# Top-MLP work moved into per-group slots behind the reductions, with a double-buffered z_sb, merged sum transposes and a halved reduced count

A Trainium2 kernel in raw Bass, reviewed for correctness before it was run.

## The reference

~~~python
import numpy as np
import jax
import jax.numpy as jnp
def _softmax(x, axis=-1):
    return jax.nn.softmax(x, axis=axis)
def _gelu(x):
    return jax.nn.gelu(x, approximate=True)
def _silu(x):
    return jax.nn.silu(x)
def _sigmoid(x):
    return jax.nn.sigmoid(x)
def _layernorm(x, axis=-1, eps=1e-05):
    m = jnp.mean(x, axis=axis, keepdims=True)
    v = jnp.var(x, axis=axis, keepdims=True)
    return (x - m) / jnp.sqrt(v + eps)
def _scatter_add(tgt, idx, src, axis=0):
    return tgt.at[idx].add(src)
def _segment_sum(src, seg, n):
    return jax.ops.segment_sum(src, seg, n)
kernel_name = 'mk_dlrm_tower_d1_rec_r8_782db6'
def setup_inputs(seed: int=0):
    np.random.seed(seed)
    _w = jnp.asarray
    def _rec_inputs():
        import jax
        import jax.numpy as jnp
        _tk = jax.random.key(seed)
        dense_ctx = jax.random.normal(jax.random.fold_in(_tk, 190), (2048, 16), jnp.float32)
        ids = jnp.stack([jax.random.randint(jax.random.fold_in(_tk, 200 + f), (2048,), 0, v, jnp.int32) for f, v in enumerate([125000, 1000, 1000, 1250, 12500, 1000, 1250, 12500, 1250, 1000, 12500, 1250, 125000, 125000, 12500, 12500, 1000, 12500, 1000, 1250, 1000, 12500, 12500, 1250, 1000, 1250, 1000, 1000, 1000, 1250, 1000, 1250])], axis=1)
        tbl_0 = 0.05 * jax.random.normal(jax.random.fold_in(_tk, 500 + 0), (125000, 64), jnp.float32)
        tbl_1 = 0.05 * jax.random.normal(jax.random.fold_in(_tk, 500 + 1), (1000, 64), jnp.float32)
        tbl_2 = 0.05 * jax.random.normal(jax.random.fold_in(_tk, 500 + 2), (1000, 64), jnp.float32)
        tbl_3 = 0.05 * jax.random.normal(jax.random.fold_in(_tk, 500 + 3), (1250, 64), jnp.float32)
        tbl_4 = 0.05 * jax.random.normal(jax.random.fold_in(_tk, 500 + 4), (12500, 64), jnp.float32)
        tbl_5 = 0.05 * jax.random.normal(jax.random.fold_in(_tk, 500 + 5), (1000, 64), jnp.float32)
        tbl_6 = 0.05 * jax.random.normal(jax.random.fold_in(_tk, 500 + 6), (1250, 64), jnp.float32)
        tbl_7 = 0.05 * jax.random.normal(jax.random.fold_in(_tk, 500 + 7), (12500, 64), jnp.float32)
        tbl_8 = 0.05 * jax.random.normal(jax.random.fold_in(_tk, 500 + 8), (1250, 64), jnp.float32)
        tbl_9 = 0.05 * jax.random.normal(jax.random.fold_in(_tk, 500 + 9), (1000, 64), jnp.float32)
        tbl_10 = 0.05 * jax.random.normal(jax.random.fold_in(_tk, 500 + 10), (12500, 64), jnp.float32)
        tbl_11 = 0.05 * jax.random.normal(jax.random.fold_in(_tk, 500 + 11), (1250, 64), jnp.float32)
        tbl_12 = 0.05 * jax.random.normal(jax.random.fold_in(_tk, 500 + 12), (125000, 64), jnp.float32)
        tbl_13 = 0.05 * jax.random.normal(jax.random.fold_in(_tk, 500 + 13), (125000, 64), jnp.float32)
        tbl_14 = 0.05 * jax.random.normal(jax.random.fold_in(_tk, 500 + 14), (12500, 64), jnp.float32)
        tbl_15 = 0.05 * jax.random.normal(jax.random.fold_in(_tk, 500 + 15), (12500, 64), jnp.float32)
        tbl_16 = 0.05 * jax.random.normal(jax.random.fold_in(_tk, 500 + 16), (1000, 64), jnp.float32)
        tbl_17 = 0.05 * jax.random.normal(jax.random.fold_in(_tk, 500 + 17), (12500, 64), jnp.float32)
        tbl_18 = 0.05 * jax.random.normal(jax.random.fold_in(_tk, 500 + 18), (1000, 64), jnp.float32)
        tbl_19 = 0.05 * jax.random.normal(jax.random.fold_in(_tk, 500 + 19), (1250, 64), jnp.float32)
        tbl_20 = 0.05 * jax.random.normal(jax.random.fold_in(_tk, 500 + 20), (1000, 64), jnp.float32)
        tbl_21 = 0.05 * jax.random.normal(jax.random.fold_in(_tk, 500 + 21), (12500, 64), jnp.float32)
        tbl_22 = 0.05 * jax.random.normal(jax.random.fold_in(_tk, 500 + 22), (12500, 64), jnp.float32)
        tbl_23 = 0.05 * jax.random.normal(jax.random.fold_in(_tk, 500 + 23), (1250, 64), jnp.float32)
        tbl_24 = 0.05 * jax.random.normal(jax.random.fold_in(_tk, 500 + 24), (1000, 64), jnp.float32)
        tbl_25 = 0.05 * jax.random.normal(jax.random.fold_in(_tk, 500 + 25), (1250, 64), jnp.float32)
        tbl_26 = 0.05 * jax.random.normal(jax.random.fold_in(_tk, 500 + 26), (1000, 64), jnp.float32)
        tbl_27 = 0.05 * jax.random.normal(jax.random.fold_in(_tk, 500 + 27), (1000, 64), jnp.float32)
        tbl_28 = 0.05 * jax.random.normal(jax.random.fold_in(_tk, 500 + 28), (1000, 64), jnp.float32)
        tbl_29 = 0.05 * jax.random.normal(jax.random.fold_in(_tk, 500 + 29), (1250, 64), jnp.float32)
        tbl_30 = 0.05 * jax.random.normal(jax.random.fold_in(_tk, 500 + 30), (1000, 64), jnp.float32)
        tbl_31 = 0.05 * jax.random.normal(jax.random.fold_in(_tk, 500 + 31), (1250, 64), jnp.float32)
        _rk = jax.random.fold_in(_tk, 7)
        W_top1 = 0.0428746 * jax.random.normal(jax.random.fold_in(_tk, 801), (544, 512), jnp.float32)
        W_top2 = 0.0441942 * jax.random.normal(jax.random.fold_in(_tk, 802), (512, 256), jnp.float32)
        W_top3 = 0.0625 * jax.random.normal(jax.random.fold_in(_tk, 803), (256, 1), jnp.float32)
        b_top1 = jnp.zeros((512,), jnp.float32)
        b_top2 = jnp.zeros((256,), jnp.float32)
        return (dense_ctx, ids, tbl_0, tbl_1, tbl_2, tbl_3, tbl_4, tbl_5, tbl_6, tbl_7, tbl_8, tbl_9, tbl_10, tbl_11, tbl_12, tbl_13, tbl_14, tbl_15, tbl_16, tbl_17, tbl_18, tbl_19, tbl_20, tbl_21, tbl_22, tbl_23, tbl_24, tbl_25, tbl_26, tbl_27, tbl_28, tbl_29, tbl_30, tbl_31, W_top1, b_top1, W_top2, b_top2, W_top3)
    dense_ctx, ids, tbl_0, tbl_1, tbl_2, tbl_3, tbl_4, tbl_5, tbl_6, tbl_7, tbl_8, tbl_9, tbl_10, tbl_11, tbl_12, tbl_13, tbl_14, tbl_15, tbl_16, tbl_17, tbl_18, tbl_19, tbl_20, tbl_21, tbl_22, tbl_23, tbl_24, tbl_25, tbl_26, tbl_27, tbl_28, tbl_29, tbl_30, tbl_31, W_top1, b_top1, W_top2, b_top2, W_top3 = _rec_inputs()
    def _L0_rec_setup():
        import jax, jax.numpy as jnp
        import numpy as np
        B, F, D = (512, 32, 64)
        II, JJ = np.triu_indices(F, k=1)
        P = II.shape[0]
        key = jax.random.key(seed)
        kx, kk = jax.random.split(key)
        x = jax.random.normal(kx, (B, F, D), dtype=jnp.float32)
        kernels = jax.random.normal(kk, (P, D, D), dtype=jnp.float32) * 0.001
        return {'x': x, 'kernels': kernels}
    _L0_rec_all = _L0_rec_setup()
    _L0_rec_in = {k: v for k, v in _L0_rec_all.items() if k in ('kernels',)}
    del _L0_rec_all
    return {'dense_ctx': dense_ctx, 'ids': ids, 'tbl_0': tbl_0, 'tbl_1': tbl_1, 'tbl_2': tbl_2, 'tbl_3': tbl_3, 'tbl_4': tbl_4, 'tbl_5': tbl_5, 'tbl_6': tbl_6, 'tbl_7': tbl_7, 'tbl_8': tbl_8, 'tbl_9': tbl_9, 'tbl_10': tbl_10, 'tbl_11': tbl_11, 'tbl_12': tbl_12, 'tbl_13': tbl_13, 'tbl_14': tbl_14, 'tbl_15': tbl_15, 'tbl_16': tbl_16, 'tbl_17': tbl_17, 'tbl_18': tbl_18, 'tbl_19': tbl_19, 'tbl_20': tbl_20, 'tbl_21': tbl_21, 'tbl_22': tbl_22, 'tbl_23': tbl_23, 'tbl_24': tbl_24, 'tbl_25': tbl_25, 'tbl_26': tbl_26, 'tbl_27': tbl_27, 'tbl_28': tbl_28, 'tbl_29': tbl_29, 'tbl_30': tbl_30, 'tbl_31': tbl_31, 'W_top1': W_top1, 'b_top1': b_top1, 'W_top2': W_top2, 'b_top2': b_top2, 'W_top3': W_top3, 'L0_rec_kernels': _L0_rec_in['kernels']}
def reference(dense_ctx, ids, tbl_0, tbl_1, tbl_2, tbl_3, tbl_4, tbl_5, tbl_6, tbl_7, tbl_8, tbl_9, tbl_10, tbl_11, tbl_12, tbl_13, tbl_14, tbl_15, tbl_16, tbl_17, tbl_18, tbl_19, tbl_20, tbl_21, tbl_22, tbl_23, tbl_24, tbl_25, tbl_26, tbl_27, tbl_28, tbl_29, tbl_30, tbl_31, W_top1, b_top1, W_top2, b_top2, W_top3, L0_rec_kernels):
    import jax
    import jax.numpy as jnp
    def _L0_rec_ref(x, kernels):
        import jax, jax.numpy as jnp
        import numpy as np
        B, F, D = (512, 32, 64)
        II, JJ = np.triu_indices(F, k=1)
        P = II.shape[0]
        z = jnp.sum(x, axis=-1)
        xi = x[:, II, :]
        xj = x[:, JJ, :]
        outer = jnp.einsum('bpd,pde,bpe->bp', xi, kernels, xj)
        return jnp.concatenate([z, outer], axis=1)
    e = jnp.stack([tbl_0[ids[:, 0]], tbl_1[ids[:, 1]], tbl_2[ids[:, 2]], tbl_3[ids[:, 3]], tbl_4[ids[:, 4]], tbl_5[ids[:, 5]], tbl_6[ids[:, 6]], tbl_7[ids[:, 7]], tbl_8[ids[:, 8]], tbl_9[ids[:, 9]], tbl_10[ids[:, 10]], tbl_11[ids[:, 11]], tbl_12[ids[:, 12]], tbl_13[ids[:, 13]], tbl_14[ids[:, 14]], tbl_15[ids[:, 15]], tbl_16[ids[:, 16]], tbl_17[ids[:, 17]], tbl_18[ids[:, 18]], tbl_19[ids[:, 19]], tbl_20[ids[:, 20]], tbl_21[ids[:, 21]], tbl_22[ids[:, 22]], tbl_23[ids[:, 23]], tbl_24[ids[:, 24]], tbl_25[ids[:, 25]], tbl_26[ids[:, 26]], tbl_27[ids[:, 27]], tbl_28[ids[:, 28]], tbl_29[ids[:, 29]], tbl_30[ids[:, 30]], tbl_31[ids[:, 31]]], axis=1)
    z = _L0_rec_ref(e, L0_rec_kernels)
    z = z.reshape(z.shape[0], -1)
    h = jnp.concatenate([z, dense_ctx], axis=1)
    h = jnp.maximum(h @ W_top1 + b_top1, 0.0)
    h = jnp.maximum(h @ W_top2 + b_top2, 0.0)
    y = h @ W_top3
    return y
_drawn_inputs = setup_inputs
def setup_inputs(seed=0):
    import zlib
    import numpy as np
    out = dict(_drawn_inputs(seed))
    spreads = {'b_top1': (0.0, 0.1), 'b_top2': (0.0, 0.1)}
    factors = {'L0_rec_kernels': 64.0}
    for name, (base, spread) in spreads.items():
        noise = np.random.default_rng([zlib.crc32(name.encode()), seed]).standard_normal(out[name].shape)
        drawn = base * np.exp(spread * noise) if base else spread * noise
        out[name] = jnp.asarray(drawn.astype(out[name].dtype))
    for name, factor in factors.items():
        out[name] = (out[name] * factor).astype(out[name].dtype)
    return out
~~~

## The kernel before

This version passed the check below.

~~~python
from contextlib import ExitStack
import concourse.bass as bass
from concourse import mybir
B, F, D = 2048, 32, 64
DENSE, H1, H2 = 16, 512, 256
P = 128
NQ = 8
QB = B // NQ
TILES = QB // P
STAGES = F // 2
GATHERS = 2 * TILES
GR = STAGES
XR = 2 * STAGES
IN_FLIGHT = 4
PR = 8
BR = 3
MR = 3
COLS = 4
def pair_index(i, j):
    return i * F - i * (i + 1) // 2 + j - i - 1
TURNED = [(1, 0), (1, 1), (1, 2), (2, 0), (2, 1), (2, 2), (3, 10), (3, 11)]
NT = len(TURNED) * TILES
EVEN = []
_rest = []
for _a in range(STAGES):
    for _m in range(_a):
        if (_a // COLS, _m) not in TURNED:
            _rest.append((_a, _a, _m, _m))
        if len(_rest) == 2:
            EVEN.append(sorted(_rest, key=lambda e: e[2]))
            _rest = []
    if _a % COLS == COLS - 1:
        EVEN.append([(_b - 1, _b, _b - 1, _b) for _b in (_a - 2, _a)])
NE = len(EVEN)
GROUP = 4
NG = NE // GROUP
NS = NE + NT
FIRST = [min(s for s, e in enumerate(EVEN) if any(a in d for d in e)) for a in range(STAGES)]
TURNED_AFTER = [8 + 49 * _i // 20 for _i in range(NT)]
STEPS = []
for _s in range(NE):
    STEPS.append(("even", _s))
    STEPS += [("turned", _i) for _i, _at in enumerate(TURNED_AFTER) if _at == _s]
STEP_OF = {e: s for s, e in enumerate(STEPS)}
K_AT = {}
_n = 0
for _what, _i in STEPS:
    if _what == "even":
        K_AT[_what, _i] = _n
        _n += 2
    elif _i % TILES == 0:
        K_AT[_what, _i // TILES] = _n
        _n += COLS
NK = _n
LAST_TURNED = {c: max(STEP_OF["turned", i] for i in range(NT) if TURNED[i // TILES][0] == c) for c, _ in TURNED}
QUADS_OF_BLOCK = 16
GROUPS_OF_BLOCK = QUADS_OF_BLOCK // GROUP
NB = NG // GROUPS_OF_BLOCK
ZTURNED, ZSHORT = NB, NB + 1
NZ = NB + 2
SUM_ROWS = F
ZLAST = SUM_ROWS + DENSE
K_LOADS = [4, 4, 8] + [16] * 7
K_OF = [n for n, size in enumerate(K_LOADS) for _ in range(size)]
STAGES_AT_ONCE = [1] + [2] * (NQ - 1)
AHEAD = {}
for _a in range(STAGES):
    AHEAD.setdefault((0, max(0, FIRST[_a] - 1)), []).append(("x", 0, _a))
AHEAD.setdefault((0, NE - 2), []).append(("s", 0, 0))
for _q in range(1, NQ):
    AHEAD.setdefault((_q, 4), []).append(("t", _q - 1, 0))
    for _n in range(H1 // P // 2):
        AHEAD.setdefault((_q, 8 + 4 * _n), []).append(("h1", _q - 1, _n))
    AHEAD.setdefault((_q, 17), []).append(("h2", _q - 1, 0))
    AHEAD.setdefault((_q, 23), []).append(("y", _q - 1, 0))
    for _a in range(0, STAGES, 2):
        _s = NE * (_q - 1) + min(39 + 16 * _a // 5, NE + FIRST[_a] - 3)
        AHEAD.setdefault(divmod(_s, NE), []).append(("x", _q, _a))
    AHEAD.setdefault((_q, 43), []).append(("s", _q, 0))
ORDER = [e for q in range(NQ) for s in range(NE) for e in AHEAD.get((q, s), [])] + [("t", NQ - 1, 0)]
PLACE = {e: n for n, e in enumerate(ORDER)}
SUM_BEHIND = (2, 3)
KEEP_Z = {GROUP * (GROUPS_OF_BLOCK * b + 1) - 1: b - 1 for b in range(1, NB)}
KEEP_LAST_Z = GROUP - 1
def dlrm_tower(nc, ids, tables, kmat, dense_t, w1, b1, w2, b2, w3, out):
    fp32, i32 = mybir.dt.float32, mybir.dt.int32
    ALU = mybir.AluOpType
    ACT = mybir.ActivationFunctionType
    AX = mybir.AxisListType
    ctx = ExitStack()
    with ctx:
        def sb(name, shape, dt=fp32):
            return ctx.enter_context(nc.sbuf_tensor(name, shape, dt))
        def pb(name, shape, dt=fp32):
            return ctx.enter_context(nc.psum_tensor(name, shape, dt))
        def sem(name):
            return ctx.enter_context(nc.semaphore(name))
        k_sb = sb("k_sb", [P, NK, P])
        x_t = sb("x_t", [P, XR, QB])
        gathered = sb("gathered", [P, TILES, GR, 2 * D])
        x_half = sb("x_half", [P, 2, D // 2])
        x_fold = sb("x_fold", [P, GR, TILES, 2, D // 4])
        prod = sb("prod", [P, PR, 2, 2 * QB])
        turned = sb("turned", [P, BR, 2, COLS * P])
        z_turned = sb("z_turned", [P, TILES, P])
        z_sb = sb("z_sb", [P, NZ, QB])
        z_nat = sb("z_nat", [P, 2, TILES, SUM_ROWS])
        w1_sb = sb("w1_sb", [P, NZ, H1])
        w2_sb = sb("w2_sb", [P, H1 // P, H2])
        h1_sb = sb("h1_sb", [P, H1 // P, QB])
        h2_sb = sb("h2_sb", [P, H2 // P, QB])
        y_sb = sb("y_sb", [1, QB])
        idx = sb("idx", [P, NQ * STAGES * GATHERS], i32)
        ident = sb("ident", [P, P])
        sel = sb("sel", [P, 62])
        b1_sb = sb("b1_sb", [P, H1 // P])
        b2_sb = sb("b2_sb", [P, H2 // P])
        w3_sb = sb("w3_sb", [P, H2 // P])
        m_ps = pb("m_ps", [P, MR, 2, 512])
        acc = pb("acc", [P, 512])
        tr = pb("tr", [P, 2, 256])
        zeroed = sem("zeroed")
        consts_ready = sem("consts_ready")
        sel_zeroed = sem("sel_zeroed")
        idx_loaded = sem("idx_loaded")
        k_loaded = [sem(f"k_loaded{n}") for n in range(len(K_LOADS))]
        small_loaded = sem("small_loaded")
        weights_loaded = sem("weights_loaded")
        dense_loaded = sem("dense_loaded")
        gather_landed = [sem(f"gather_landed{r}") for r in range(IN_FLIGHT)]
        tr_filled = sem("tr_filled")
        tr_kept = sem("tr_kept")
        step_done = sem("step_done")
        prod_ready = sem("prod_ready")
        reduced = sem("reduced")
        x_halved = sem("x_halved")
        x_folded = sem("x_folded")
        x_summed = sem("x_summed")
        turned_summed = sem("turned_summed")
        z_kept = sem("z_kept")
        h1_summed = sem("h1_summed")
        h1_ready = sem("h1_ready")
        h2_summed = sem("h2_summed")
        h2_ready = sem("h2_ready")
        y_summed = sem("y_summed")
        y_ready = sem("y_ready")
        y_stored = sem("y_stored")
        LAST = NQ - 1
        def place(what, q, n):
            return PLACE[what, q, n] + 1
        def place_of_stage(q, a):
            return place("x", q, a - a % STAGES_AT_ONCE[q])
        def slot(q, a):
            return (q * STAGES + a) % XR
        block = ctx.enter_context(nc.Block())
        @block.gpsimd
        def _(pool):
            nc.gpsimd.memset(ident[:], 0.0).then_inc(zeroed, 1)
            pool.wait_ge(zeroed, 1)
            nc.gpsimd.affine_select(out=ident[:], in_=ident[:], compare_op=ALU.not_equal, fill=1.0,
                                    base=0, pattern=[[-1, P]], channel_multiplier=1).then_inc(consts_ready, 1)
            pool.wait_ge(idx_loaded, 16)
            def halve(k):
                G, n = divmod(k, GATHERS)
                t, f = divmod(n, 2)
                at = gathered[:, t, G % GR, f * D:(f + 1) * D]
                pool.wait_ge(gather_landed[k % IN_FLIGHT], (k // IN_FLIGHT + 1) * 16)
                if k > 1:
                    pool.wait_ge(x_folded, k - 1)
                nc.gpsimd.tensor_tensor(x_half[:, k % 2, :], at[:, 0:D // 2], at[:, D // 2:D], ALU.add).then_inc(x_halved, 1)
            def fold(k):
                G, n = divmod(k, GATHERS)
                t, f = divmod(n, 2)
                pool.wait_ge(x_halved, k + 1)
                if n == 0 and G >= GR:
                    pool.wait_ge(x_summed, G - GR + 1)
                nc.gpsimd.tensor_tensor(x_fold[:, G % GR, t, f, :], x_half[:, k % 2, 0:D // 4],
                                        x_half[:, k % 2, D // 4:D // 2], ALU.add).then_inc(x_folded, 1)
            for k in range(NQ * STAGES * GATHERS):
                G, n = divmod(k, GATHERS)
                q, a = divmod(G, STAGES)
                t, f = divmod(n, 2)
                if k >= IN_FLIGHT:
                    halve(k - IN_FLIGHT)
                if k > IN_FLIGHT:
                    fold(k - IN_FLIGHT - 1)
                if n == 0 and G >= GR:
                    pool.wait_ge(tr_filled, place_of_stage(q - 1, a))
                    pool.wait_ge(x_halved, (G - GR + 1) * GATHERS)
                    if a // COLS in LAST_TURNED:
                        pool.wait_ge(prod_ready, (q - 1) * NS + LAST_TURNED[a // COLS] + 1)
                nc.gpsimd.indirect_dma_start(
                    out=gathered[:, t, G % GR, f * D:(f + 1) * D], out_offset=None, in_=tables[2 * (STAGES - 1 - a) + f],
                    in_offset=bass.IndirectOffsetOnAxis(ap=idx[:, k:k + 1], axis=0),
                ).then_inc(gather_landed[k % IN_FLIGHT], 16)
            for k in range(NQ * STAGES * GATHERS - IN_FLIGHT, NQ * STAGES * GATHERS):
                halve(k)
                fold(k - 1)
            fold(NQ * STAGES * GATHERS - 1)
        @block.sync
        def _(sp):
            sp.dma_start(idx[:], ids).then_inc(idx_loaded, 16)
            at = 0
            for n, size in enumerate(K_LOADS):
                sp.dma_start(k_sb[:, at:at + size, :], kmat[:, at * P:(at + size) * P].rearrange("p (d n) -> p d n", n=P)).then_inc(k_loaded[n], 16)
                at += size
            sp.dma_start(b1_sb[:], b1).then_inc(small_loaded, 16)
            sp.dma_start(b2_sb[:], b2).then_inc(small_loaded, 16)
            sp.dma_start(w3_sb[:], w3).then_inc(small_loaded, 16)
            sp.dma_start(w1_sb[:], w1.rearrange("(k p) n -> p k n", p=P)).then_inc(weights_loaded, 16)
            sp.dma_start(w2_sb[:], w2.rearrange("(k p) n -> p k n", p=P)).then_inc(weights_loaded, 16)
            for q in range(NQ):
                if q:
                    sp.wait_ge(tr_kept, place("h1", q - 1, 1))
                sp.dma_start(z_sb[SUM_ROWS:ZLAST, ZSHORT, :], dense_t[:, q * QB:(q + 1) * QB]).then_inc(dense_loaded, 16)
                if q:
                    sp.wait_ge(tr_kept, place("y", q - 1, 0))
                    sp.dma_start(out[:, (q - 1) * QB:q * QB], y_sb[:]).then_inc(y_stored, 16)
            sp.wait_ge(y_ready, 1)
            sp.dma_start(out[:, LAST * QB:NQ * QB], y_sb[:]).then_inc(y_stored, 16)
            sp.wait_ge(y_stored, 16 * NQ)
        @block.scalar
        def _(act):
            def keep_x(q, a):
                act.wait_ge(tr_filled, place("x", q, a))
                n = STAGES_AT_ONCE[q]
                if q >= 2:
                    act.wait_ge(prod_ready, (q - 1) * NS)
                nc.scalar.activation(x_t[:, slot(q, a):slot(q, a) + n, :], tr[:, 0:n, :], ACT.Copy).then_inc(tr_kept, 1)
            def keep_h1(q, n):
                act.wait_ge(tr_filled, place("h1", q, n))
                for c in range(2):
                    last = nc.scalar.activation(h1_sb[:, 2 * n + c, :], tr[:, c, :], ACT.Relu,
                                                bias=b1_sb[:, 2 * n + c:2 * n + c + 1])
                last.then_inc(tr_kept, 1)
            def keep_h2(q):
                act.wait_ge(tr_filled, place("h2", q, 0))
                for c in range(2):
                    last = nc.scalar.activation(h2_sb[:, c, :], tr[:, c, :], ACT.Relu, bias=b2_sb[:, c:c + 1])
                last.then_inc(tr_kept, 1)
            def keep_y(q):
                act.wait_ge(tr_filled, place("y", q, 0))
                if q:
                    act.wait_ge(y_stored, 16 * q)
                nc.scalar.activation(y_sb[:], tr[0:1, 0, :], ACT.Copy).then_inc(tr_kept, 1)
            def keep_sums(q):
                act.wait_ge(tr_filled, place("s", q, 0))
                nc.scalar.activation(z_sb[0:SUM_ROWS, ZSHORT, :], tr[0:SUM_ROWS, 0, :], ACT.Copy).then_inc(tr_kept, 1)
            def keep_turned(q):
                act.wait_ge(tr_filled, place("t", q, 0))
                nc.scalar.activation(z_sb[:, ZTURNED, :], tr[:, 0, :], ACT.Copy).then_inc(tr_kept, 1)
            def keep(what, q, n):
                if what == "x":
                    keep_x(q, n)
                elif what == "s":
                    keep_sums(q)
                elif what == "t":
                    keep_turned(q)
                elif what == "h1":
                    keep_h1(q, n)
                elif what == "h2":
                    keep_h2(q)
                else:
                    keep_y(q)
            def keep_z(q, b):
                act.wait_ge(reduced, q * NE + QUADS_OF_BLOCK * (b + 1))
                nc.scalar.activation(z_sb[:, b, :], acc[:, 0:QB], ACT.Copy).then_inc(z_kept, 1)
            def sum_turned(q, i, f):
                c, t = divmod(i, TILES)
                act.wait_ge(prod_ready, q * NS + STEP_OF["turned", i] + 1)
                for u in range(2 * COLS):
                    n = 2 * COLS * f + u
                    row = turned[:, (q * NT + i) % BR, f, u * D:(u + 1) * D]
                    last = nc.scalar.activation(row, row, ACT.Copy, accum_out=z_turned[:, t, 16 * c + n:16 * c + n + 1])
                last.then_inc(turned_summed, 1)
            def sums_due(step):
                for f in (1, 0):
                    q, at = divmod(step - SUM_BEHIND[f], NS)
                    if 0 <= q < NQ and STEPS[at][0] == "turned":
                        sum_turned(q, STEPS[at][1], f)
            act.wait_ge(small_loaded, 48)
            for q in range(NQ):
                for s, (kind, n) in enumerate(STEPS):
                    if kind == "even":
                        for what in AHEAD.get((q, n), ()):
                            keep(*what)
                        if n in KEEP_Z:
                            keep_z(q, KEEP_Z[n])
                        if q and n == KEEP_LAST_Z:
                            keep_z(q - 1, NB - 1)
                    sums_due(q * NS + s)
            for step in range(NQ * NS, NQ * NS + max(SUM_BEHIND)):
                sums_due(step)
            keep_z(LAST, NB - 1)
            keep_turned(LAST)
            for n in range(H1 // P):
                act.wait_ge(h1_summed, n + 1)
                nc.scalar.activation(h1_sb[:, n, :], m_ps[:, n // 2, n % 2, 0:QB], ACT.Relu,
                                     bias=b1_sb[:, n:n + 1]).then_inc(h1_ready, 1)
            for n in range(H2 // P):
                act.wait_ge(h2_summed, n + 1)
                nc.scalar.activation(h2_sb[:, n, :], m_ps[:, 2, n, 0:QB], ACT.Relu,
                                     bias=b2_sb[:, n:n + 1]).then_inc(h2_ready, 1)
            act.wait_ge(y_summed, 1)
            act.wait_ge(y_stored, 16 * LAST)
            nc.scalar.activation(y_sb[:], tr[0:1, 0, :], ACT.Copy).then_inc(y_ready, 1)
        @block.vector
        def _(dve):
            nc.vector.memset(sel[:], 0.0).then_inc(sel_zeroed, 1)
            dve.wait_ge(sel_zeroed, 1)
            nc.vector.memset(sel[0:D, 30:31], 1.0).then_inc(consts_ready, 1)
            nc.vector.memset(sel[D:P, 31:32], 1.0).then_inc(consts_ready, 1)
            def sum_x(q, a):
                G = q * STAGES + a
                dve.wait_ge(x_folded, (G + 1) * GATHERS)
                if q >= 2 and a == 0:
                    dve.wait_ge(tr_filled, place("s", q - 2, 0))
                nc.vector.tensor_reduce(z_nat[:, q % 2, :, 2 * a:2 * a + 2], x_fold[:, G % GR, :, :, :],
                                        axis=AX.X, op=ALU.add).then_inc(x_summed, 1)
            def product(q, e):
                p, r, (one, two) = q * NS + STEP_OF["even", e], q * NE + e, EVEN[e]
                dve.wait_ge(step_done, p + 1)
                if r >= PR:
                    dve.wait_ge(reduced, r - PR + 1)
                m, n = slot(q, one[2]), slot(q, two[2])
                if one[2] != one[3]:
                    other = x_t[:, m:m + 4, :].rearrange("p (e u) n -> p u e n", u=2)
                elif m == n:
                    other = x_t[:, m, :].unsqueeze(1).unsqueeze(1).to_broadcast([P, 2, 2, QB])
                else:
                    other = x_t[:, m:n + 1:n - m, :].unsqueeze(1).to_broadcast([P, 2, 2, QB])
                nc.vector.tensor_tensor(prod[:, r % PR, :, :].rearrange("p u (e n) -> p u e n", e=2),
                                        m_ps[:, p % MR, :, :].rearrange("p u (e n) -> p u e n", e=2),
                                        other, ALU.mult).then_inc(prod_ready, 1)
            def turned_product(q, i):
                c, t = divmod(i, TILES)
                p, r, first = q * NS + STEP_OF["turned", i], q * NT + i, COLS * TURNED[c][0]
                if t == 0:
                    for landed in gather_landed:
                        dve.wait_ge(landed, (q * STAGES + first + COLS) * GATHERS // IN_FLIGHT * 16)
                dve.wait_ge(step_done, p + 1)
                if r >= BR:
                    dve.wait_ge(turned_summed, 2 * (r - BR + 1))
                at = (q * STAGES + first) % GR
                other = gathered[:, t, at:at + COLS, :].rearrange("p c n -> p (c n)").unsqueeze(1).to_broadcast([P, 2, COLS * P])
                nc.vector.tensor_tensor(turned[:, r % BR, :, :], m_ps[:, p % MR, :, :], other, ALU.mult).then_inc(prod_ready, 1)
            for q in range(NQ):
                for kind, n in STEPS:
                    if kind == "turned":
                        turned_product(q, n)
                        continue
                    for what, h, a in AHEAD.get((q, n), ()):
                        if what == "x":
                            for b in range(a, a + STAGES_AT_ONCE[h]):
                                sum_x(h, b)
                    product(q, n)
        @block.tensor
        def _(pe):
            pe.wait_ge(consts_ready, 3)
            def free_tr(what, q, n):
                if PLACE[what, q, n]:
                    pe.wait_ge(tr_kept, PLACE[what, q, n])
            def transpose(q, a):
                G, n = q * STAGES + a, STAGES_AT_ONCE[q]
                for landed in gather_landed:
                    pe.wait_ge(landed, (G + n) * GATHERS // IN_FLIGHT * 16)
                free_tr("x", q, a)
                for c in range(n):
                    for t in range(TILES):
                        last = nc.tensor.transpose(tr[:, c, t * P:(t + 1) * P], gathered[:, t, (G + c) % GR, :], ident[:])
                last.then_inc(tr_filled, 1)
            def sums(q):
                pe.wait_ge(x_summed, (q + 1) * STAGES)
                for t in range(TILES):
                    last = nc.tensor.transpose(tr[0:SUM_ROWS, 0, t * P:(t + 1) * P], z_nat[:, q % 2, t, :], ident[:])
                last.then_inc(tr_filled, 1)
            def turned_sums(q):
                pe.wait_ge(turned_summed, 2 * (q + 1) * NT)
                for t in range(TILES):
                    last = nc.tensor.transpose(tr[:, 0, t * P:(t + 1) * P], z_turned[:, t, :], ident[:])
                last.then_inc(tr_filled, 1)
            def layer1_begin(n, to):
                nc.tensor.matmul(to, w1_sb[0:ZLAST, ZSHORT, n * P:(n + 1) * P], z_sb[0:ZLAST, ZSHORT, :],
                                 start=True, stop=False)
                for b in range(NB - 1):
                    nc.tensor.matmul(to, w1_sb[:, b, n * P:(n + 1) * P], z_sb[:, b, :], start=False, stop=False)
            def layer1_end(n, to):
                for b in (NB - 1, ZTURNED):
                    last = nc.tensor.matmul(to, w1_sb[:, b, n * P:(n + 1) * P], z_sb[:, b, :],
                                            start=False, stop=(b == ZTURNED))
                return last
            def layer2(n, to):
                for c in range(H1 // P):
                    last = nc.tensor.matmul(to, w2_sb[:, c, n * P:(n + 1) * P], h1_sb[:, c, :],
                                            start=(c == 0), stop=(c == H1 // P - 1))
                return last
            def layer3(to):
                for c in range(H2 // P):
                    last = nc.tensor.matmul(to, w3_sb[:, c:c + 1], h2_sb[:, c, :],
                                            start=(c == 0), stop=(c == H2 // P - 1))
                return last
            def fill(what, q, n):
                if what == "x":
                    transpose(q, n)
                    return
                free_tr(what, q, n)
                if what == "s":
                    sums(q)
                elif what == "t":
                    turned_sums(q)
                elif what == "h1":
                    if n == 0:
                        pe.wait_ge(weights_loaded, 32)
                        pe.wait_ge(z_kept, (q + 1) * NB)
                        pe.wait_ge(dense_loaded, 16 * (q + 1))
                    for c in range(2):
                        layer1_begin(2 * n + c, tr[:, c, :])
                        last = layer1_end(2 * n + c, tr[:, c, :])
                    last.then_inc(tr_filled, 1)
                elif what == "h2":
                    pe.wait_ge(tr_kept, place("h1", q, 1))
                    for c in range(2):
                        last = layer2(c, tr[:, c, :])
                    last.then_inc(tr_filled, 1)
                else:
                    pe.wait_ge(tr_kept, place("h2", q, 0))
                    layer3(tr[0:1, 0, :]).then_inc(tr_filled, 1)
            def multiply(q, e):
                p, at = q * NS + STEP_OF["even", e], K_AT["even", e]
                if q == 0:
                    pe.wait_ge(k_loaded[K_OF[at]], 16)
                for a in range(STAGES):
                    if FIRST[a] == e and (a == STAGES - 1 or FIRST[a + 1] != e):
                        pe.wait_ge(tr_kept, place_of_stage(q, a))
                if p >= MR:
                    pe.wait_ge(prod_ready, p - MR + 1)
                for n, (a0, a1, _, _) in enumerate(EVEN[e]):
                    nc.tensor.matmul(m_ps[:, p % MR, 0, n * QB:(n + 1) * QB], k_sb[0:D, at + n, :], x_t[0:D, slot(q, a0), :],
                                     start=True, stop=True)
                    last = nc.tensor.matmul(m_ps[:, p % MR, 1, n * QB:(n + 1) * QB], k_sb[D:P, at + n, :], x_t[D:P, slot(q, a1), :],
                                            start=True, stop=True)
                last.then_inc(step_done, 1)
            def multiply_turned(q, i):
                c, t = divmod(i, TILES)
                p, at, m = q * NS + STEP_OF["turned", i], K_AT["turned", c], TURNED[c][1]
                if q == 0 and t == 0:
                    pe.wait_ge(k_loaded[K_OF[at]], 16)
                    pe.wait_ge(k_loaded[K_OF[at + COLS - 1]], 16)
                if t == 0:
                    pe.wait_ge(tr_kept, place_of_stage(q, m))
                pe.wait_ge(prod_ready, p - MR + 1)
                for f in range(2):
                    last = nc.tensor.matmul(m_ps[:, p % MR, f, :], x_t[f * D:(f + 1) * D, slot(q, m), t * P:(t + 1) * P],
                                            k_sb[f * D:(f + 1) * D, at:at + COLS, :].rearrange("p c n -> p (c n)"),
                                            start=True, stop=True)
                last.then_inc(step_done, 1)
            def reduce(q, g):
                if g % GROUPS_OF_BLOCK == 0 and (q or g):
                    pe.wait_ge(z_kept, q * NB + g // GROUPS_OF_BLOCK)
                for e in range(GROUP * g, GROUP * (g + 1)):
                    row = e % QUADS_OF_BLOCK
                    pe.wait_ge(prod_ready, q * NS + STEP_OF["even", e] + 1)
                    for c in range(4):
                        n, u = divmod(c, 2)
                        last = nc.tensor.matmul(acc[c * 32:c * 32 + 32, 0:QB], sel[:, 30 - 2 * row:62 - 2 * row],
                                                prod[:, (q * NE + e) % PR, u, n * QB:(n + 1) * QB],
                                                start=(row == 0), stop=(row == QUADS_OF_BLOCK - 1))
                    last.then_inc(reduced, 1)
            for q in range(NQ):
                for kind, n in STEPS:
                    if kind == "turned":
                        multiply_turned(q, n)
                        continue
                    for what in AHEAD.get((q, n), ()):
                        fill(*what)
                    multiply(q, n)
                    if n % GROUP == GROUP - 1:
                        if n >= GROUP:
                            reduce(q, n // GROUP - 1)
                        elif q:
                            reduce(q - 1, NG - 1)
            reduce(LAST, NG - 1)
            pe.wait_ge(dense_loaded, 16 * NQ)
            pe.wait_ge(tr_kept, place("s", LAST, 0))
            pe.wait_ge(z_kept, NQ * NB - 1)
            pe.wait_ge(prod_ready, NQ * NS)
            for n in range(H1 // P):
                layer1_begin(n, m_ps[:, n // 2, n % 2, 0:QB])
            fill("t", LAST, 0)
            pe.wait_ge(tr_kept, place("t", LAST, 0))
            pe.wait_ge(z_kept, NQ * NB)
            for n in range(H1 // P):
                layer1_end(n, m_ps[:, n // 2, n % 2, 0:QB]).then_inc(h1_summed, 1)
            pe.wait_ge(h1_ready, H1 // P)
            for n in range(H2 // P):
                layer2(n, m_ps[:, 2, n, 0:QB]).then_inc(h2_summed, 1)
            pe.wait_ge(h2_ready, H2 // P)
            pe.wait_ge(tr_kept, len(ORDER))
            layer3(tr[0:1, 0, :]).then_inc(y_summed, 1)
def kernel(**inputs):
    import numpy as np
    import concourse.bacc as bacc
    from concourse.bass_utils import run_bass_kernel_spmd
    ids = np.asarray(inputs["ids"])
    k_in = np.asarray(inputs["L0_rec_kernels"])
    w1_in = np.asarray(inputs["W_top1"])
    ids_l = ids.reshape(NQ, TILES, P, STAGES, 2)[:, :, :, ::-1, :].transpose(2, 0, 3, 1, 4)
    k_l = np.zeros((P, NK, P), k_in.dtype)
    w1_l = np.zeros((NZ, P, H1), w1_in.dtype)
    def pair(i, j):
        p = pair_index(min(i, j), max(i, j))
        return (k_in[p] if i < j else k_in[p].T), w1_in[F + p]
    for e, doubles in enumerate(EVEN):
        b, row = divmod(e, QUADS_OF_BLOCK)
        for n, (a0, a1, u0, u1) in enumerate(doubles):
            for half, (a, u) in enumerate(((a0, u0), (a1, u1))):
                i = 2 * (STAGES - 1 - a) + half
                for t in range(2):
                    j = 2 * (STAGES - 1 - u) + t
                    if i == j or (u0 != u1 and t == half):
                        continue
                    k_l[half * D:half * D + D, K_AT["even", e] + n, t * D:t * D + D], w1_l[b, 32 * (2 * n + half) + 2 * row + t] = pair(i, j)
    for c, (block, m) in enumerate(TURNED):
        for half in range(2):
            i = 2 * (STAGES - 1 - m) + half
            for n in range(2 * COLS):
                a, t = COLS * block + n // 2, n % 2
                j = 2 * (STAGES - 1 - a) + t
                k_l[half * D:half * D + D, K_AT["turned", c] + n // 2, t * D:t * D + D], w1_l[ZTURNED, 16 * c + 8 * half + n] = pair(i, j)
    for f in range(F):
        w1_l[ZSHORT, F - 2 - 2 * (f // 2) + f % 2] = w1_in[f]
    w1_l[ZSHORT, SUM_ROWS:ZLAST] = w1_in[w1_in.shape[0] - DENSE:]
    arrays = {
        "ids": np.ascontiguousarray(ids_l).reshape(P, NQ * STAGES * GATHERS),
        "kmat": k_l.reshape(P, NK * P),
        "dense_t": np.ascontiguousarray(np.asarray(inputs["dense_ctx"]).T),
        "w1": w1_l.reshape(NZ * P, H1),
        "b1": np.ascontiguousarray(np.asarray(inputs["b_top1"]).reshape(H1 // P, P).T),
        "w2": np.ascontiguousarray(inputs["W_top2"]),
        "b2": np.ascontiguousarray(np.asarray(inputs["b_top2"]).reshape(H2 // P, P).T),
        "w3": np.ascontiguousarray(np.asarray(inputs["W_top3"]).reshape(H2 // P, P).T),
    }
    for f in range(F):
        arrays[f"tbl_{f}"] = np.ascontiguousarray(inputs[f"tbl_{f}"])
    nc = bacc.Bacc("TRN2", target_bir_lowering=False, num_devices=1)
    aps = {name: nc.dram_tensor(f"in_{name}", a.shape, mybir.dt.from_np(a.dtype), kind="ExternalInput").ap()
           for name, a in arrays.items()}
    out = nc.dram_tensor("out_y", (1, B), mybir.dt.float32, kind="ExternalOutput").ap()
    dlrm_tower(nc, aps["ids"], [aps[f"tbl_{f}"] for f in range(F)], aps["kmat"], aps["dense_t"],
               aps["w1"], aps["b1"], aps["w2"], aps["b2"], aps["w3"], out)
    r = run_bass_kernel_spmd(nc, [{f"in_{n}": a for n, a in arrays.items()}], core_ids=[0])
    return np.asarray(r.results[0]["out_y"]).reshape(B, 1)
~~~

## The change

The change spreads the dense tower of the previous batch slice over the pair-interaction steps of the current one, one 256-column fill at a time, placed after the group reductions through the new `BEHIND` table. `z_sb` gets two halves indexed by `q % 2`, so a slice's features can be written while the earlier slice is still being read. The field-sum and turned-sum transposes become one "t" fill. The short block runs at full height over zeroed rows, and `reduced` counts once per two quads to save semaphore traffic.

~~~diff
--- before.py
+++ after.py
@@ -62,23 +62,19 @@
 ZLAST = SUM_ROWS + DENSE
 K_LOADS = [4, 4, 8] + [16] * 7
 K_OF = [n for n, size in enumerate(K_LOADS) for _ in range(size)]
 STAGES_AT_ONCE = [1] + [2] * (NQ - 1)
-AHEAD = {}
+STAGE_AHEAD_OF = [38, 42, 46, NE + 2, NE + 6, NE + 10, NE + 18, NE + 26]
+AHEAD, BEHIND = {}, {}
 for _a in range(STAGES):
     AHEAD.setdefault((0, max(0, FIRST[_a] - 1)), []).append(("x", 0, _a))
-AHEAD.setdefault((0, NE - 2), []).append(("s", 0, 0))
 for _q in range(1, NQ):
-    AHEAD.setdefault((_q, 4), []).append(("t", _q - 1, 0))
-    for _n in range(H1 // P // 2):
-        AHEAD.setdefault((_q, 8 + 4 * _n), []).append(("h1", _q - 1, _n))
-    AHEAD.setdefault((_q, 17), []).append(("h2", _q - 1, 0))
-    AHEAD.setdefault((_q, 23), []).append(("y", _q - 1, 0))
+    for _g, _e in ((1, ("t", 0)), (2, ("h1", 0)), (3, ("h1", 1)), (4, ("h1", 2)), (5, ("h1", 3)),
+                   (7, ("h2", 0)), (8, ("h2", 1)), (10, ("y", 0))):
+        BEHIND[_q, GROUP * _g + GROUP - 1] = [(_e[0], _q - 1, _e[1])]
     for _a in range(0, STAGES, 2):
-        _s = NE * (_q - 1) + min(39 + 16 * _a // 5, NE + FIRST[_a] - 3)
-        AHEAD.setdefault(divmod(_s, NE), []).append(("x", _q, _a))
-    AHEAD.setdefault((_q, 43), []).append(("s", _q, 0))
-ORDER = [e for q in range(NQ) for s in range(NE) for e in AHEAD.get((q, s), [])] + [("t", NQ - 1, 0)]
+        AHEAD.setdefault(divmod(NE * (_q - 1) + STAGE_AHEAD_OF[_a // 2], NE), []).append(("x", _q, _a))
+ORDER = [e for q in range(NQ) for s in range(NE) for e in AHEAD.get((q, s), []) + BEHIND.get((q, s), [])] + [("t", NQ - 1, 0)]
 PLACE = {e: n for n, e in enumerate(ORDER)}
 SUM_BEHIND = (2, 3)
 KEEP_Z = {GROUP * (GROUPS_OF_BLOCK * b + 1) - 1: b - 1 for b in range(1, NB)}
 KEEP_LAST_Z = GROUP - 1
@@ -102,9 +98,9 @@
         x_fold = sb("x_fold", [P, GR, TILES, 2, D // 4])
         prod = sb("prod", [P, PR, 2, 2 * QB])
         turned = sb("turned", [P, BR, 2, COLS * P])
         z_turned = sb("z_turned", [P, TILES, P])
-        z_sb = sb("z_sb", [P, NZ, QB])
+        z_sb = sb("z_sb", [P, 2, NZ, QB])
         z_nat = sb("z_nat", [P, 2, TILES, SUM_ROWS])
         w1_sb = sb("w1_sb", [P, NZ, H1])
         w2_sb = sb("w2_sb", [P, H1 // P, H2])
         h1_sb = sb("h1_sb", [P, H1 // P, QB])
@@ -121,8 +117,9 @@
         tr = pb("tr", [P, 2, 256])
         zeroed = sem("zeroed")
         consts_ready = sem("consts_ready")
         sel_zeroed = sem("sel_zeroed")
+        z_zeroed = sem("z_zeroed")
         idx_loaded = sem("idx_loaded")
         k_loaded = [sem(f"k_loaded{n}") for n in range(len(K_LOADS))]
         small_loaded = sem("small_loaded")
         weights_loaded = sem("weights_loaded")
@@ -208,12 +205,13 @@
             sp.dma_start(b2_sb[:], b2).then_inc(small_loaded, 16)
             sp.dma_start(w3_sb[:], w3).then_inc(small_loaded, 16)
             sp.dma_start(w1_sb[:], w1.rearrange("(k p) n -> p k n", p=P)).then_inc(weights_loaded, 16)
             sp.dma_start(w2_sb[:], w2.rearrange("(k p) n -> p k n", p=P)).then_inc(weights_loaded, 16)
+            sp.wait_ge(z_zeroed, 1)
             for q in range(NQ):
-                if q:
-                    sp.wait_ge(tr_kept, place("h1", q - 1, 1))
-                sp.dma_start(z_sb[SUM_ROWS:ZLAST, ZSHORT, :], dense_t[:, q * QB:(q + 1) * QB]).then_inc(dense_loaded, 16)
+                if q >= 2:
+                    sp.wait_ge(tr_kept, place("h1", q - 2, H1 // P - 1))
+                sp.dma_start(z_sb[SUM_ROWS:ZLAST, q % 2, ZSHORT, :], dense_t[:, q * QB:(q + 1) * QB]).then_inc(dense_loaded, 16)
                 if q:
                     sp.wait_ge(tr_kept, place("y", q - 1, 0))
                     sp.dma_start(out[:, (q - 1) * QB:q * QB], y_sb[:]).then_inc(y_stored, 16)
             sp.wait_ge(y_ready, 1)
@@ -228,44 +226,35 @@
                     act.wait_ge(prod_ready, (q - 1) * NS)
                 nc.scalar.activation(x_t[:, slot(q, a):slot(q, a) + n, :], tr[:, 0:n, :], ACT.Copy).then_inc(tr_kept, 1)
             def keep_h1(q, n):
                 act.wait_ge(tr_filled, place("h1", q, n))
-                for c in range(2):
-                    last = nc.scalar.activation(h1_sb[:, 2 * n + c, :], tr[:, c, :], ACT.Relu,
-                                                bias=b1_sb[:, 2 * n + c:2 * n + c + 1])
-                last.then_inc(tr_kept, 1)
-            def keep_h2(q):
-                act.wait_ge(tr_filled, place("h2", q, 0))
-                for c in range(2):
-                    last = nc.scalar.activation(h2_sb[:, c, :], tr[:, c, :], ACT.Relu, bias=b2_sb[:, c:c + 1])
-                last.then_inc(tr_kept, 1)
+                nc.scalar.activation(h1_sb[:, n, :], tr[:, 0, :], ACT.Relu, bias=b1_sb[:, n:n + 1]).then_inc(tr_kept, 1)
+            def keep_h2(q, n):
+                act.wait_ge(tr_filled, place("h2", q, n))
+                nc.scalar.activation(h2_sb[:, n, :], tr[:, 0, :], ACT.Relu, bias=b2_sb[:, n:n + 1]).then_inc(tr_kept, 1)
             def keep_y(q):
                 act.wait_ge(tr_filled, place("y", q, 0))
                 if q:
                     act.wait_ge(y_stored, 16 * q)
                 nc.scalar.activation(y_sb[:], tr[0:1, 0, :], ACT.Copy).then_inc(tr_kept, 1)
             def keep_sums(q):
-                act.wait_ge(tr_filled, place("s", q, 0))
-                nc.scalar.activation(z_sb[0:SUM_ROWS, ZSHORT, :], tr[0:SUM_ROWS, 0, :], ACT.Copy).then_inc(tr_kept, 1)
-            def keep_turned(q):
                 act.wait_ge(tr_filled, place("t", q, 0))
-                nc.scalar.activation(z_sb[:, ZTURNED, :], tr[:, 0, :], ACT.Copy).then_inc(tr_kept, 1)
+                nc.scalar.activation(z_sb[:, q % 2, ZTURNED, :], tr[:, 0, :], ACT.Copy)
+                nc.scalar.activation(z_sb[0:SUM_ROWS, q % 2, ZSHORT, :], tr[0:SUM_ROWS, 1, :], ACT.Copy).then_inc(tr_kept, 1)
             def keep(what, q, n):
                 if what == "x":
                     keep_x(q, n)
-                elif what == "s":
+                elif what == "t":
                     keep_sums(q)
-                elif what == "t":
-                    keep_turned(q)
                 elif what == "h1":
                     keep_h1(q, n)
                 elif what == "h2":
-                    keep_h2(q)
+                    keep_h2(q, n)
                 else:
                     keep_y(q)
             def keep_z(q, b):
-                act.wait_ge(reduced, q * NE + QUADS_OF_BLOCK * (b + 1))
-                nc.scalar.activation(z_sb[:, b, :], acc[:, 0:QB], ACT.Copy).then_inc(z_kept, 1)
+                act.wait_ge(reduced, (q * NE + QUADS_OF_BLOCK * (b + 1)) // 2)
+                nc.scalar.activation(z_sb[:, q % 2, b, :], acc[:, 0:QB], ACT.Copy).then_inc(z_kept, 1)
             def sum_turned(q, i, f):
                 c, t = divmod(i, TILES)
                 act.wait_ge(prod_ready, q * NS + STEP_OF["turned", i] + 1)
                 for u in range(2 * COLS):
@@ -287,13 +276,15 @@
                         if n in KEEP_Z:
                             keep_z(q, KEEP_Z[n])
                         if q and n == KEEP_LAST_Z:
                             keep_z(q - 1, NB - 1)
+                        for what in BEHIND.get((q, n), ()):
+                            keep(*what)
                     sums_due(q * NS + s)
             for step in range(NQ * NS, NQ * NS + max(SUM_BEHIND)):
                 sums_due(step)
             keep_z(LAST, NB - 1)
-            keep_turned(LAST)
+            keep_sums(LAST)
             for n in range(H1 // P):
                 act.wait_ge(h1_summed, n + 1)
                 nc.scalar.activation(h1_sb[:, n, :], m_ps[:, n // 2, n % 2, 0:QB], ACT.Relu,
                                      bias=b1_sb[:, n:n + 1]).then_inc(h1_ready, 1)
@@ -309,20 +300,21 @@
             nc.vector.memset(sel[:], 0.0).then_inc(sel_zeroed, 1)
             dve.wait_ge(sel_zeroed, 1)
             nc.vector.memset(sel[0:D, 30:31], 1.0).then_inc(consts_ready, 1)
             nc.vector.memset(sel[D:P, 31:32], 1.0).then_inc(consts_ready, 1)
+            nc.vector.memset(z_sb[:, :, ZSHORT, :], 0.0).then_inc(z_zeroed, 1)
             def sum_x(q, a):
                 G = q * STAGES + a
                 dve.wait_ge(x_folded, (G + 1) * GATHERS)
                 if q >= 2 and a == 0:
-                    dve.wait_ge(tr_filled, place("s", q - 2, 0))
+                    dve.wait_ge(tr_filled, place("t", q - 2, 0))
                 nc.vector.tensor_reduce(z_nat[:, q % 2, :, 2 * a:2 * a + 2], x_fold[:, G % GR, :, :, :],
                                         axis=AX.X, op=ALU.add).then_inc(x_summed, 1)
             def product(q, e):
                 p, r, (one, two) = q * NS + STEP_OF["even", e], q * NE + e, EVEN[e]
                 dve.wait_ge(step_done, p + 1)
                 if r >= PR:
-                    dve.wait_ge(reduced, r - PR + 1)
+                    dve.wait_ge(reduced, (r - PR) // 2 + 1)
                 m, n = slot(q, one[2]), slot(q, two[2])
                 if one[2] != one[3]:
                     other = x_t[:, m:m + 4, :].rearrange("p (e u) n -> p u e n", u=2)
                 elif m == n:
@@ -369,26 +361,19 @@
                     for t in range(TILES):
                         last = nc.tensor.transpose(tr[:, c, t * P:(t + 1) * P], gathered[:, t, (G + c) % GR, :], ident[:])
                 last.then_inc(tr_filled, 1)
             def sums(q):
+                pe.wait_ge(turned_summed, 2 * (q + 1) * NT)
                 pe.wait_ge(x_summed, (q + 1) * STAGES)
                 for t in range(TILES):
-                    last = nc.tensor.transpose(tr[0:SUM_ROWS, 0, t * P:(t + 1) * P], z_nat[:, q % 2, t, :], ident[:])
+                    nc.tensor.transpose(tr[:, 0, t * P:(t + 1) * P], z_turned[:, t, :], ident[:])
+                for t in range(TILES):
+                    last = nc.tensor.transpose(tr[0:SUM_ROWS, 1, t * P:(t + 1) * P], z_nat[:, q % 2, t, :], ident[:])
                 last.then_inc(tr_filled, 1)
-            def turned_sums(q):
-                pe.wait_ge(turned_summed, 2 * (q + 1) * NT)
-                for t in range(TILES):
-                    last = nc.tensor.transpose(tr[:, 0, t * P:(t + 1) * P], z_turned[:, t, :], ident[:])
-                last.then_inc(tr_filled, 1)
-            def layer1_begin(n, to):
-                nc.tensor.matmul(to, w1_sb[0:ZLAST, ZSHORT, n * P:(n + 1) * P], z_sb[0:ZLAST, ZSHORT, :],
-                                 start=True, stop=False)
-                for b in range(NB - 1):
-                    nc.tensor.matmul(to, w1_sb[:, b, n * P:(n + 1) * P], z_sb[:, b, :], start=False, stop=False)
-            def layer1_end(n, to):
-                for b in (NB - 1, ZTURNED):
-                    last = nc.tensor.matmul(to, w1_sb[:, b, n * P:(n + 1) * P], z_sb[:, b, :],
-                                            start=False, stop=(b == ZTURNED))
+            def layer1(q, n, to, blocks, begin, end):
+                for b in blocks:
+                    last = nc.tensor.matmul(to, w1_sb[:, b, n * P:(n + 1) * P], z_sb[:, q % 2, b, :],
+                                            start=(begin and b == blocks[0]), stop=(end and b == blocks[-1]))
                 return last
             def layer2(n, to):
                 for c in range(H1 // P):
                     last = nc.tensor.matmul(to, w2_sb[:, c, n * P:(n + 1) * P], h1_sb[:, c, :],
@@ -403,28 +388,21 @@
                 if what == "x":
                     transpose(q, n)
                     return
                 free_tr(what, q, n)
-                if what == "s":
+                if what == "t":
                     sums(q)
-                elif what == "t":
-                    turned_sums(q)
                 elif what == "h1":
                     if n == 0:
                         pe.wait_ge(weights_loaded, 32)
                         pe.wait_ge(z_kept, (q + 1) * NB)
                         pe.wait_ge(dense_loaded, 16 * (q + 1))
-                    for c in range(2):
-                        layer1_begin(2 * n + c, tr[:, c, :])
-                        last = layer1_end(2 * n + c, tr[:, c, :])
-                    last.then_inc(tr_filled, 1)
+                    layer1(q, n, tr[:, 0, :], range(NZ), True, True).then_inc(tr_filled, 1)
                 elif what == "h2":
-                    pe.wait_ge(tr_kept, place("h1", q, 1))
-                    for c in range(2):
-                        last = layer2(c, tr[:, c, :])
-                    last.then_inc(tr_filled, 1)
+                    pe.wait_ge(tr_kept, place("h1", q, H1 // P - 1))
+                    layer2(n, tr[:, 0, :]).then_inc(tr_filled, 1)
                 else:
-                    pe.wait_ge(tr_kept, place("h2", q, 0))
+                    pe.wait_ge(tr_kept, place("h2", q, H2 // P - 1))
                     layer3(tr[0:1, 0, :]).then_inc(tr_filled, 1)
             def multiply(q, e):
                 p, at = q * NS + STEP_OF["even", e], K_AT["even", e]
                 if q == 0:
@@ -464,9 +442,10 @@
                         n, u = divmod(c, 2)
                         last = nc.tensor.matmul(acc[c * 32:c * 32 + 32, 0:QB], sel[:, 30 - 2 * row:62 - 2 * row],
                                                 prod[:, (q * NE + e) % PR, u, n * QB:(n + 1) * QB],
                                                 start=(row == 0), stop=(row == QUADS_OF_BLOCK - 1))
-                    last.then_inc(reduced, 1)
+                    if e % 2:
+                        last.then_inc(reduced, 1)
             for q in range(NQ):
                 for kind, n in STEPS:
                     if kind == "turned":
                         multiply_turned(q, n)
@@ -478,20 +457,21 @@
                         if n >= GROUP:
                             reduce(q, n // GROUP - 1)
                         elif q:
                             reduce(q - 1, NG - 1)
+                    for what in BEHIND.get((q, n), ()):
+                        fill(*what)
             reduce(LAST, NG - 1)
+            fill("t", LAST, 0)
             pe.wait_ge(dense_loaded, 16 * NQ)
-            pe.wait_ge(tr_kept, place("s", LAST, 0))
             pe.wait_ge(z_kept, NQ * NB - 1)
             pe.wait_ge(prod_ready, NQ * NS)
             for n in range(H1 // P):
-                layer1_begin(n, m_ps[:, n // 2, n % 2, 0:QB])
-            fill("t", LAST, 0)
+                layer1(LAST, n, m_ps[:, n // 2, n % 2, 0:QB], range(NB - 1), True, False)
             pe.wait_ge(tr_kept, place("t", LAST, 0))
             pe.wait_ge(z_kept, NQ * NB)
             for n in range(H1 // P):
-                layer1_end(n, m_ps[:, n // 2, n % 2, 0:QB]).then_inc(h1_summed, 1)
+                layer1(LAST, n, m_ps[:, n // 2, n % 2, 0:QB], (NB - 1, ZTURNED, ZSHORT), False, True).then_inc(h1_summed, 1)
             pe.wait_ge(h1_ready, H1 // P)
             for n in range(H2 // P):
                 layer2(n, m_ps[:, 2, n, 0:QB]).then_inc(h2_summed, 1)
             pe.wait_ge(h2_ready, H2 // P)
~~~

## The check

The check is the build for the chip, then a run in the instruction-level simulator with its race detector on. The run must end, and the outputs must be finite and agree with the reference within bounds. The ways it can end:

A. it passes
B. a data race: two accesses to the same memory (SBUF, PSUM or DRAM) that nothing orders, a PSUM bank conflict among them
C. a semaphore race: a wait that different increments can meet, or an increment or clear that is not ordered with a wait and can change what the wait sees
D. deadlock or hang: instructions wait on each other for ever, whether the build finds the cycle, the simulator stops, or the run times out
E. NaN or inf turns up in an output or on the way
F. wrong values: finite, but they differ from the reference by more than the check allows
G. a read of memory that was never written or still holds another tile's data, or an access out of bounds
H. the build refuses the kernel: no space, an operand or instruction that the hardware rules do not allow, or a check of the builder such as low-precision accumulation
I. the chip stops the program with an error

## The review, before the run

The constants work out as NE = 48, NT = 16, NS = 64, NB = 3, NZ = 5.

**Fill order.** PE, ACT and `ORDER` all walk AHEAD then BEHIND, so the `tr_filled`/`tr_kept` places agree. For q ≥ 1, stage pairs land at −10, −6, −2, 2, 6, 10, 18 and 26. First uses are 0, 0, 4, 5, 10, 15, 24 and 34, so none is late.

**Stage swap.** `x(1,0)` at step 38 now precedes `x(0,15)` at step 39. The 16th `x_summed` increment is therefore stage 16, not stage 15.
- `sums(0)` also waits on `turned_summed` ≥ 32, which follows DVE work issued after `sum_x(0,15)`.
- `fold` of G = 31 follows the Pool's `prod_ready` wait for the last turned product of q = 0. Both uses are safe.

**Gather progress.** `sum_x(q,a+1)` needs the gathers of stage a+2. Those need transposes and turned products of slice q−1 that come earlier on PE and DVE. No cycle was found.

**`reduced`.** It counts one per odd e. `(r - PR) // 2 + 1` covers quad r−8 and at most r−7, both in the group PE reduces before multiplying r's group. `keep_z` waits on exact even totals. Safe.

**`z_turned`.** It has one buffer. ACT waits for "t" of q−1 at step 7 and first rewrites it at step 11. Safe.

**`z_nat`.** `sum_x(q,0)` waits for `place("t", q - 2, 0)`. Safe.

**`z_sb` data.**
- The memset precedes the dense loads through `z_zeroed`. It precedes ACT's writes through DVE order, `x_summed` and `tr_filled`.
- Rows 48–127 of the short block are zero, as are the matching rows of `w1_l`.
- Overwrites of a half come after `h1(q-2,3)`.

**Tail, PSUM, space.**
- The tail groups hold one bank each and cover blocks 0–1, then 2, 3, 4.
- `tr` is refilled only after every earlier keep.
- SBUF comes to about 200,200 bytes per partition, under the roughly 208 KiB usable.

**`dense_loaded`: least trust.** The SP loop issues
`sp.dma_start(z_sb[SUM_ROWS:ZLAST, q % 2, ZSHORT, :], ...).then_inc(dense_loaded, 16)`.
Its only guard before the load is now `if q >= 2`. For q = 0 and q = 1 the two loads go out back to back on one semaphore. PE's first wait is `pe.wait_ge(dense_loaded, 16 * (q + 1))`, that is 16, in `fill("h1", 0, 0)`.

Two transfers can now supply 32 increments toward that 16. Part of load 0 plus part of load 1 satisfies it, and so does load 1 alone. The DMA page of the Trainium skill says a DMA raises its semaphore piecewise as its engines finish. It adds that two in-flight DMAs sharing a semaphore can pass a wait before the first has landed, and that sharing a queue does not order completions.

Nothing else orders load 0 before PE's read of half 0. SP never waits on `dense_loaded`.

The overlap recurs in later slices. Load 2 is issued after `y(0)` is kept, around step 43 of slice 1. PE waits for 32 only at step 11 of slice 2. Nobody has confirmed load 1 by then, so loads 1 and 2 can both meet that wait.

The old code had no such overlap. `sp.wait_ge(tr_kept, place("h1", q - 1, 1))` stood before every load from q = 1, and PE had already consumed the previous load's count by then. That wait guarded the single buffer and also kept one load in flight per semaphore. Doubling the buffer removed both duties.

The rest of the kernel avoids this pattern. Each `k_loaded[n]` has its own semaphore. `gather_landed` is four-way, with a wait before reuse. `small_loaded` and `weights_loaded` are waited on only at full totals.

In simulated time the early loads probably land long before step 11, so values should be right. The exposure is to the race detector. A pass requires the detector to treat loads on the SP queue as finishing in order.

Chances: A 20%, B 6%, C 66%, D 3%, E 1%, F 1%, G 1%, H 2%, I 0%.

Forecast: C.

## The result

The version failed with a semaphore race.

~~~text
SemaphoreRace: PE (I-10267) waits for semaphore $117 dense_loaded >= 16, which can be met by SP (I-4591) (incremented it to 16) and also by SP (I-4592) (incremented it to 32): on hardware the wait may pass after either.
~~~

## The repair

A later version passed the same check. Against the failing version:

~~~diff
--- before.py
+++ after.py
@@ -123,7 +123,7 @@
         k_loaded = [sem(f"k_loaded{n}") for n in range(len(K_LOADS))]
         small_loaded = sem("small_loaded")
         weights_loaded = sem("weights_loaded")
-        dense_loaded = sem("dense_loaded")
+        dense_loaded = [sem(f"dense_loaded{r}") for r in range(2)]
         gather_landed = [sem(f"gather_landed{r}") for r in range(IN_FLIGHT)]
         tr_filled = sem("tr_filled")
         tr_kept = sem("tr_kept")
@@ -210,7 +210,7 @@
             for q in range(NQ):
                 if q >= 2:
                     sp.wait_ge(tr_kept, place("h1", q - 2, H1 // P - 1))
-                sp.dma_start(z_sb[SUM_ROWS:ZLAST, q % 2, ZSHORT, :], dense_t[:, q * QB:(q + 1) * QB]).then_inc(dense_loaded, 16)
+                sp.dma_start(z_sb[SUM_ROWS:ZLAST, q % 2, ZSHORT, :], dense_t[:, q * QB:(q + 1) * QB]).then_inc(dense_loaded[q % 2], 16)
                 if q:
                     sp.wait_ge(tr_kept, place("y", q - 1, 0))
                     sp.dma_start(out[:, (q - 1) * QB:q * QB], y_sb[:]).then_inc(y_stored, 16)
@@ -395,7 +395,7 @@
                     if n == 0:
                         pe.wait_ge(weights_loaded, 32)
                         pe.wait_ge(z_kept, (q + 1) * NB)
-                        pe.wait_ge(dense_loaded, 16 * (q + 1))
+                        pe.wait_ge(dense_loaded[q % 2], 16 * (q // 2 + 1))
                     layer1(q, n, tr[:, 0, :], range(NZ), True, True).then_inc(tr_filled, 1)
                 elif what == "h2":
                     pe.wait_ge(tr_kept, place("h1", q, H1 // P - 1))
@@ -462,7 +462,7 @@
                         fill(*what)
             reduce(LAST, NG - 1)
             fill("t", LAST, 0)
-            pe.wait_ge(dense_loaded, 16 * NQ)
+            pe.wait_ge(dense_loaded[LAST % 2], 16 * (LAST // 2 + 1))
             pe.wait_ge(z_kept, NQ * NB - 1)
             pe.wait_ge(prod_ready, NQ * NS)
             for n in range(H1 // P):
~~~

## Why

**The fault.** All eight dense loads count on one semaphore, and the change lets two of them be outstanding before PE confirms the first.

The SP loop issues
`sp.dma_start(z_sb[SUM_ROWS:ZLAST, q % 2, ZSHORT, :], dense_t[:, q * QB:(q + 1) * QB]).then_inc(dense_loaded, 16)`.
Within a trip, the only guard in front of it is `if q >= 2:` with `sp.wait_ge(tr_kept, place("h1", q - 2, H1 // P - 1))`. In trip q = 0 SP issues load 0. The store branch is skipped because `if q:` is false. In trip q = 1 the guard is skipped too, so load 1 follows with no wait in between.

PE's first wait on the semaphore is in `fill("h1", 0, 0)`. `BEHIND` places it at `GROUP * 2 + GROUP - 1` = 11, so it stands after step 11 of slice 1. It reads `pe.wait_ge(dense_loaded, 16 * (q + 1))` with q = 0, which is 16.

Only this trip gives the value 16, so it is the wait in the message. The two increments the message names, "incremented it to 16" and "incremented it to 32", are loads 0 and 1, the first two on that semaphore. Their instruction numbers, I-4591 and I-4592, are adjacent, as back-to-back issue would give.

The wait means "load 0 has landed". Once load 1 can also add to the count, a value of 16 no longer proves that. No other wait on PE's path covers load 0.

**Why the old version passed.** It had `sp.wait_ge(tr_kept, place("h1", q - 1, 1))` before every load from q = 1. That fill stands after PE's wait for load q−1, so at most one load was outstanding. The wait was needed for the single `z_sb` buffer and also kept the count unambiguous. With two halves it could be loosened for the buffer, but not for the counter.

**The same overlap later.** Load 2 is issued once `y(0)` is kept, and its fill stands after step 43 of slice 1. PE waits for load 1, at 32, only after step 11 of slice 2. By the code that wait is ambiguous too. The message shows only the first case.

**The repair.** `dense_loaded` becomes two semaphores, picked by `q % 2` at the load and at both PE waits, with threshold `16 * (q // 2 + 1)`.
- Slices 0 to 7 wait for 16, 16, 32, 32, 48, 48, 64 and 64.
- Each semaphore receives four loads, 64 in all, so the tail's `16 * (LAST // 2 + 1)` = 64 is a full total.
- Load q shares its semaphore with load q−2. SP's wait on `place("h1", q - 2, H1 // P - 1)` comes after PE's wait for load q−2, so one load at most is outstanding per semaphore.

This cures the fault. Each wait can now be met only when the load it names has fully landed, and the loads still run ahead into the other half. All four hunks belong to the cure: the declaration, the increment, the wait in `fill` and the wait in the tail. The other lines of the large change are untouched in the repaired version, which passed.

**Not settled.** The failing run shows no output values, so whether stale data was ever read is unknown. Bringing back a wait before load q on `h1` of slice q−1 should also remove the ambiguity, at the cost of the prefetch; that is not run.

## On a chip

It could do harm on a chip: the Trainium skill's DMA page says a transfer raises its semaphore piecewise as its engines finish, that transfers on one queue need not complete in order, and it reports stale reads on trn2 when two in-flight DMAs shared a semaphore. PE could then multiply dense rows that still hold the memset's zeros, or slice q−2's data in later trips, giving finite wrong values. How likely that is here is not shown, since load 0 is issued long before PE's wait after step 11 of slice 1.

## The review in hindsight

The review named the right letter, semaphore, wait and pair of loads. It asked what the removed wait had been doing besides protecting the buffer: "That wait guarded the single buffer and also kept one load in flight per semaphore." Before that it had counted SP's first two trips, found that `if q >= 2` leaves loads 0 and 1 back to back, and set their 32 increments against PE's wait for 16. The message reports exactly that pair.

It also closed the tempting way out. SP's queue order does not order completions, and the review saw that a pass would need the detector to assume otherwise. The comparison with `gather_landed`, where a wait stands before reuse, and with `small_loaded` and `weights_loaded`, waited on only at full totals, separated the safe shared counters from the unsafe one.

The later overlap of loads 1 and 2 follows from the code, but the message does not report it. One detail is loose: "so does load 1 alone". By the DMA page an engine's increment lands only after that engine's earlier writes, so if both loads use the same engines, as their equal shapes suggest, on a chip it is a mix of the two loads that could meet 16 early. The verdict does not rest on that detail.

## What to carry to other kernels

When a buffer is doubled and a wait is loosened to match, check the completion semaphore as well as the buffer: the old wait may also have kept a single DMA outstanding on that counter. For every intermediate threshold, list the DMAs that can be issued before the waiter passes; if more unconfirmed DMAs can raise the count than the threshold still needs, the wait does not prove that the one it means has landed. Use one semaphore per in-flight slot, with a wait that confirms the slot's previous DMA before the next is issued, or wait only for the full total.
